# A change to a kernel

A Trainium2 kernel in Tile for eight cores. Each change is traced through the code before it is run; then its result is given, and at the end why.

## The inputs

From the reference program:

~~~python
kernel_name = 'mk_sandwich_d1_jaxref_r4_60825c'
~~~

The reference program's inputs, by name, type and shape, before any split over the cores:

~~~text
L0_attn_hidden_states: bfloat16 [4, 1024, 512]
L0_attn_Wq: bfloat16 [2048, 512]
L0_attn_bq: bfloat16 [2048]
L0_attn_Wk: bfloat16 [512, 512]
L0_attn_bk: bfloat16 [512]
L0_attn_Wv: bfloat16 [512, 512]
L0_attn_bv: bfloat16 [512]
L0_attn_Wo: bfloat16 [512, 2048]
L0_ffn_gate_w: bfloat16 [32, 512]
L0_ffn_bias_corr: bfloat16 [32]
L0_ffn_up_w: bfloat16 [32, 256, 512]
L0_ffn_down_w: bfloat16 [32, 512, 256]
L0_ffn_shared_up_w: bfloat16 [1024, 512]
L0_ffn_shared_down_w: bfloat16 [512, 1024]
~~~

## The kernel

This version passes the check below.

~~~python
import contextlib
import numpy as np
import concourse.bass as bass
import concourse.tile as tile
from concourse import mybir
from concourse.libnrt import PhysicalAddress, get_dma_mask_from_physical, logical_to_physical_core_id
F = mybir.dt.float32
B = mybir.dt.bfloat16
U32 = mybir.dt.uint32
A = mybir.AluOpType
AF = mybir.ActivationFunctionType
X = mybir.AxisListType.X
PSUM = bass.MemoryType.PSUM
POOL = mybir.EngineType.Pool
GROUPS = [list(range(8))]
PAD = -(2.0 ** 99)
HIT = -(2.0 ** 100)
def input_shard_spec():
    c8 = ("core_a", "core_b", "hbm")
    return {
        "L0_attn_hidden_states": (("core_a", "core_b"), "hbm", None),
        "L0_attn_Wq": (c8, None),
        "L0_attn_Wo": (None, c8),
        "L0_ffn_up_w": (c8, None, None),
        "L0_ffn_down_w": (c8, None, None),
        "L0_ffn_shared_up_w": (c8, None),
        "L0_ffn_shared_down_w": (None, c8),
    }
def _phys(arm, rank):
    return logical_to_physical_core_id(arm.logical - arm.logical % 8 + rank)
def _mask(arm, src, dst):
    return get_dma_mask_from_physical(_phys(arm, src), _phys(arm, dst))
def _send(cc, arm, dst_rank, out_ap, in_ap, sem):
    pa = PhysicalAddress.from_phys(_phys(arm, dst_rank))
    cc.remote_dma(out_ap, in_ap, remote_sem=sem, pid=pa.pnc, routing_id=pa.rid,
                  dma_engine_mask=_mask(arm, arm.logical % 8, dst_rank))
def _constants():
    p = np.arange(128)
    e, rt = p // 32, p % 32
    c = {}
    c["ident"] = np.eye(128)
    c["tri"] = (p[:, None] <= p[None, :])
    same = e[:, None] == e[None, :]
    c["pre"] = same & (rt[:, None] < rt[None, :])
    c["inc"] = same & (rt[:, None] <= rt[None, :])
    c["iota"] = np.tile(np.arange(256)[None, :], (128, 1))
    c["row"] = np.stack([512 * (rt // 4) + 256 * (rt % 4 // 2), rt % 2], 1)
    cb = np.concatenate([np.asarray(v, np.float32) for v in c.values()], 1)
    cols, off = {}, 0
    for k, v in c.items():
        cols[k] = (off, v.shape[1])
        off += v.shape[1]
    f = {}
    f["slot"] = p[:, None] + 128 * np.arange(2)[None, :]
    f["trash"] = 3840.0 + p[:, None] + 128 * (np.arange(8)[None, :] % 2)
    cf = np.concatenate([np.asarray(v, np.float32) for v in f.values()], 1)
    off = 0
    for k, v in f.items():
        cols[k] = (off, v.shape[1])
        off += v.shape[1]
    return cb, cf, cols
def kernel(tc, ins, outs):
    import ml_dtypes
    nc = tc.nc
    V = nc.vector
    i = {k[3:]: v[tuple(slice(None) for _ in v.shape)] for k, v in ins.items()}
    out = outs[0][:, :, :]
    xin = i["attn_hidden_states"]
    cb_, cf_, ccol = _constants()
    ctb = nc.inline_tensor(cb_.astype(ml_dtypes.bfloat16), name="ctb")
    ctf = nc.inline_tensor(cf_, name="ctf")
    xg = nc.dram_tensor("xg", [4096, 512], B)
    dense = nc.dram_tensor("dense", [4096 + 256, 512], B)
    with contextlib.ExitStack() as st:
        sb = st.enter_context(tc.tile_pool(name="sb", bufs=1))
        wk = st.enter_context(tc.tile_pool(name="wk", bufs=2))
        ps = st.enter_context(tc.tile_pool(name="ps", bufs=1, space=PSUM))
        def trp():
            return ps.tile([128, 8, 128], B, name="tr", tag="mm", bufs=4)
        def mmp(shape):
            return ps.tile(shape, F, name="mm", tag="mm", bufs=4)
        def pair(which):
            return ps.tile([128, 2, 512], F, name="pr" + which, tag="pr" + which)
        def after(dma, ins):
            tc.add_manual_dep(dma.ins, ins.ins.name,
                              mybir.DependencyInfo(mybir.DependencyClass.Sync, mybir.DependencyReason.DATA),
                              reason="the send takes the DMA engines first")
        def transpose8(blocks, dst, eng):
            tp = trp()
            for n, b_ in enumerate(blocks):
                nc.tensor.transpose(tp[:, n, :], b_, ident)
            n = len(blocks)
            if eng == "a":
                nc.scalar.copy(dst, tp[:, 0:n, :])
            else:
                V.tensor_copy(dst, tp[:, 0:n, :])
        nc.scalar.preload_act_table_set("natural_log_exp_and_others")
        x = sb.tile([128, 4, 512], B, name="x")
        cst = sb.tile([128, cb_.shape[1]], B, name="cst")
        csf = sb.tile([128, cf_.shape[1]], F, name="csf")
        early = sb.tile([128, 16384], B, name="early", tag="FIN")
        def part_of(o, cnt, pat=None, **kw):
            ap = early[:, o:o + cnt]
            return ap.rearrange(pat, **kw) if pat else ap
        xnT = part_of(0, 2048, "p (a f) -> p a f", a=4)
        wkvn = part_of(2048, 4096, "p (n a f) -> p n a f", n=2, a=4)
        wkv = part_of(6144, 4096, "p (n a f) -> p n a f", n=2, a=4)
        wqs = part_of(10240, 1024)
        won = part_of(11264, 1024, "p (a f) -> p a f", a=4)
        sun = part_of(12288, 512)
        sdn = part_of(12800, 512, "p (a f) -> p a f", a=4)
        wqn = part_of(13312, 1024, "p (a f) -> p a f", a=2)
        xT = part_of(14336, 2048, "p (t a f) -> p t a f", t=4, a=4)
        eun = sb.tile([128, 4, 2, 512], B, name="eun", tag="HS")
        edn = sb.tile([128, 4, 4, 256], B, name="edn", tag="YE")
        ld = nc.sync.dma_start
        la = nc.scalar.dma_start
        for t in range(4):
            ld(out=x[:, t, :], in_=xin[0, t * 128:(t + 1) * 128, :])
        la(out=cst[:], in_=ctb[:])
        la(out=wqn, in_=i["attn_Wq"].rearrange("(h p) c -> p h c", p=128))
        gwn = sb.tile([32, 512], B, name="gwn")
        la(out=gwn[:], in_=i["ffn_gate_w"])
        ld(out=wkvn[:, 0], in_=i["attn_Wk"].rearrange("(j p) c -> p j c", p=128))
        ld(out=wkvn[:, 1], in_=i["attn_Wv"].rearrange("(j p) c -> p j c", p=128))
        brow = sb.tile([2, 1024], B, name="brow")
        nc.gpsimd.memset(brow[:, 0:512], 1.0)
        bqn = sb.tile([16, 128], B, name="bqn")
        gbr = sb.tile([1, 32], B, name="gbr")
        nc.gpsimd.dma_start(out=brow[0:1, 0:512], in_=i["attn_bk"].unsqueeze(0))
        nc.gpsimd.dma_start(out=brow[0:1, 512:1024], in_=i["attn_bv"].unsqueeze(0))
        ld(out=won, in_=i["attn_Wo"].rearrange("(o p) e -> p o e", p=128))
        ld(out=sun, in_=i["ffn_shared_up_w"])
        ld(out=sdn, in_=i["ffn_shared_down_w"].rearrange("(o p) e -> p o e", p=128))
        nc.gpsimd.dma_start(out=bqn[:], in_=i["attn_bq"].rearrange("(h d) -> h d", d=128))
        nc.gpsimd.dma_start(out=gbr[:], in_=i["ffn_bias_corr"].unsqueeze(0))
        nc.gpsimd.dma_start(out=csf[:], in_=ctf[:])
        zero = sb.tile([128, 544], B, name="zero")
        nc.gpsimd.memset(zero[:], 0.0)
        def C(name):
            o, n = ccol[name]
            return (csf if name in ("slot", "trash") else cst)[:, o:o + n]
        ident = C("ident")
        iota = C("iota")
        ones = sb.tile([128, 128], B, name="ones")
        V.memset(ones[:], 1.0)
        def const(v, name):
            t_ = sb.tile([128, 1], F, name=name)
            V.memset(t_[:], v)
            return t_
        eps5, eps6, neg1 = const(1e-5, "eps5"), const(1e-6, "eps6"), const(-1.0, "neg1")
        def ln_stats(src, name):
            s6 = wk.tile([128, 6], F, name=name + "6", tag="s6")
            V.bn_stats(s6[:], src)
            mv = wk.tile([128, 2], F, name=name + "mv", tag="mv")
            V.bn_aggr(mv[:], s6[:])
            rs = wk.tile([128, 1], F, name=name + "rs", tag="rs")
            nc.scalar.activation(rs[:], mv[:, 1:2], AF.Ln, bias=eps5[:])
            nc.scalar.activation(rs[:], rs[:], AF.Exp, scale=-0.5)
            return mv, rs
        xn = sb.tile([128, 4, 512], B, name="xn", tag="N")
        def ln1(t):
            mv, rs = ln_stats(x[:, t, :], f"l1{t}")
            V.tensor_scalar(xn[:, t, :], x[:, t, :], mv[:, 0:1], rs[:], A.subtract, A.mult)
            transpose8([xn[:, t, cc * 128:cc * 128 + 128] for cc in range(4)],
                       xnT[:, :, t * 128:t * 128 + 128], "a")
        big = sb.tile([128, 16384], B, name="big", tag="BIG")
        sqT = big[:, 0:8192].rearrange("p (h f) -> p h f", h=16)
        wqT = big[:, 8192:16384].rearrange("p (h c f) -> p h c f", h=16, c=4)
        for t in range(4):
            transpose8([x[:, t, cc * 128:cc * 128 + 128] for cc in range(4)], xT[:, t], "a")
        ln1(0)
        transpose8([wqn[:, h, cc * 128:cc * 128 + 128] for h in range(2) for cc in range(4)],
                   wqs.rearrange("p (h f) -> p h f", f=128), "v")
        wqd = big[:, 8192:16384].rearrange("p (r f) -> p r f", r=8)
        with tc.collective(replica_groups=GROUPS, shared_outs=[wqd], sems=1, stream="wq") as cc_:
            (s0,) = cc_.sems
            inc = cc_.remote_dma_broadcast_einops(wqd, wqs, remote_sem=s0, repeat="R p f -> S p R f")
            wq_sent = cc_.last_trigger
            cc_.wait_inc(s0, inc, acquire=[wqd])
        after(ld(out=eun[:], in_=i["ffn_up_w"].rearrange("e (h p) d -> p e h d", p=128)), wq_sent)
        after(ld(out=edn[:], in_=i["ffn_down_w"].rearrange("e (o p) h -> p e o h", p=128)), wq_sent)
        for t in range(1, 4):
            ln1(t)
        wkT, wvT = wkv[:, 0], wkv[:, 1]
        for n, wT in ((0, wkT), (1, wvT)):
            for a in range(2):
                transpose8([wkvn[:, n, j, cc * 128:cc * 128 + 128] for cc in (2 * a, 2 * a + 1) for j in range(4)],
                           wT[:, 2 * a:2 * a + 2, :], "av"[a])
        gwp = trp()
        for cc in range(4):
            nc.tensor.transpose(gwp[:, cc, 0:32], gwn[:, cc * 128:cc * 128 + 128], ident[0:32, 0:32])
        gwT = sb.tile([128, 4, 32], B, name="gwT")
        V.tensor_copy(gwT[:], gwp[:, 0:4, 0:32])
        bvp = mmp([128, 512])
        nc.tensor.matmul(bvp[:], lhsT=ones[0:1, :], rhs=brow[0:1, 512:1024], start=True, stop=True)
        bvb = sb.tile([128, 4, 128], F, name="bvb")
        nc.scalar.copy(bvb[:].rearrange("p g e -> p (g e)"), bvp[:])
        sk = sb.tile([128, 4, 512], B, name="sk", tag="S")
        vx = sb.tile([128, 4, 4, 129], B, name="vx", tag="T")
        nc.gpsimd.memset(vx[:, :, :, 128:129], 1.0)
        for t in range(4):
            kp = mmp([128, 512])
            for cc in range(4):
                nc.tensor.matmul(kp[:], lhsT=xnT[:, cc, t * 128:t * 128 + 128], rhs=wkT[:, cc, :], start=cc == 0, stop=False)
            nc.tensor.matmul(kp[:], lhsT=ones[0:2, :], rhs=brow[:, 0:512], start=False, stop=True)
            ek = wk.tile([128, 512], B, name="ek", tag="em")
            nc.scalar.activation(ek[:], kp[:], AF.Exp, bias=neg1[:])
            V.scalar_tensor_tensor(out=sk[:, t, :], in0=ek[:], scalar=1.0, in1=kp[:], op0=A.min, op1=A.max)
            vp = mmp([128, 512])
            for cc in range(4):
                nc.tensor.matmul(vp[:], lhsT=xnT[:, cc, t * 128:t * 128 + 128], rhs=wvT[:, cc, :], start=cc == 0, stop=cc == 3)
            V.tensor_tensor(vx[:, t, :, 0:128], vp[:].rearrange("p (g e) -> p g e", g=4), bvb[:], A.add)
        kvs = sb.tile([128, 516], B, name="kvs")
        for g2 in range(2):
            kvp = mmp([128, 2, 129])
            for gg in range(2):
                g = g2 * 2 + gg
                for t in range(4):
                    nc.tensor.matmul(kvp[:, gg, :], lhsT=sk[:, t, g * 128:g * 128 + 128], rhs=vx[:, t, g, :], start=t == 0, stop=t == 3)
            if g2:
                V.tensor_copy(kvs[:, g2 * 258:g2 * 258 + 258], kvp[:].rearrange("p g e -> p (g e)"))
            else:
                nc.scalar.copy(kvs[:, g2 * 258:g2 * 258 + 258], kvp[:].rearrange("p g e -> p (g e)"))
        kvr = sb.tile([128, 516], B, name="kvr")
        with tc.collective(replica_groups=GROUPS, shared_outs=[kvr[:]], sems=1, stream="kv") as cc_:
            (s0,) = cc_.sems
            for arm in tc.SwitchCoreId([POOL], n=128):
                r_ = arm.logical % 8
                _send(cc_, arm, r_ ^ 1, kvr[:], kvs[:], s0)
                cc_.wait_inc(s0, _mask(arm, r_ ^ 1, r_).bit_count(), acquire=[kvr[:]])
        wst = sb.tile([128, 8, 1152], B, name="wst", tag="WO")
        sst = sb.tile([128, 8, 1024], B, name="sst")
        wos = sb.tile([128, 1152], B, name="wos")
        sos = sb.tile([128, 1024], B, name="sos")
        transpose8([won[:, ob, h * 128:h * 128 + 128] for h in range(2) for ob in range(4)],
                   wos[:, 0:1024].rearrange("p (h f) -> p h f", f=128), "v")
        transpose8([sun[:, cc * 128:cc * 128 + 128] for cc in range(4)] + [sdn[:, ob, :] for ob in range(4)],
                   sos[:].rearrange("p (h f) -> p h f", f=128), "a")
        wgp = mmp([128, 2, 32])
        for h in range(2):
            for ob in range(4):
                nc.tensor.matmul(wgp[:, h, :], lhsT=won[:, ob, h * 128:h * 128 + 128], rhs=gwT[:, ob, :], start=ob == 0, stop=ob == 3)
        wgo = wos[:, 1024:1152].rearrange("p (h a f) -> p h a f", h=2, a=2)
        V.tensor_copy(wgo[:, :, 0, :], wgp[:])
        V.tensor_tensor(wgo[:, :, 1, :], wgp[:], wgo[:, :, 0, :], A.subtract)
        with tc.collective(replica_groups=GROUPS, shared_outs=[wst[:]], sems=1, stream="wo") as cc_:
            (s0,) = cc_.sems
            inc = cc_.remote_dma_broadcast_einops(wst[:], wos[:], remote_sem=s0, repeat="R p f -> S p R f")
            cc_.wait_inc(s0, inc, acquire=[wst[:]])
        with tc.collective(replica_groups=GROUPS, shared_outs=[sst[:]], sems=1, stream="sh") as cc_:
            (s0,) = cc_.sems
            inc = cc_.remote_dma_broadcast_einops(sst[:], sos[:], remote_sem=s0, repeat="R p f -> S p R f")
            wo_sent = cc_.last_trigger
            cc_.wait_inc(s0, inc, acquire=[sst[:]])
        dflat = dense[:, :].rearrange("(a b) c -> a (b c)", b=34).rearrange("a (n f) -> a n f", n=32)
        for n in range(4):
            after(ld(out=dflat[:, 8 * n:8 * n + 8, :], in_=zero[:].unsqueeze(1).broadcast_to([128, 8, 544])), wo_sent)
        def woT(h):
            return wst[:, h // 2, (h % 2) * 512:(h % 2) * 512 + 512]
        def wg(h):
            return wst[:, h // 2, 1024 + (h % 2) * 64:1024 + (h % 2) * 64 + 64]
        def suT(hb, cc):
            return sst[:, hb, cc * 128:cc * 128 + 128]
        def sdT(hb):
            return sst[:, hb, 512:1024]
        bqp = trp()
        nc.tensor.transpose(bqp[:, 0, 0:16], bqn[:], ident[0:16, 0:16])
        bq = sb.tile([128, 16], F, name="bq")
        bq1 = sb.tile([128, 16], F, name="bq1")
        V.tensor_copy(bq[:], bqp[:, 0, 0:16])
        V.tensor_scalar(bq1[:], bq[:], 1.0, None, A.add)
        kv = sb.tile([128, 4, 129], B, name="kv")
        ksb = sb.tile([128, 4, 128], B, name="ksb")
        def qhead(h):
            qp = mmp([128, 512])
            for cc in range(4):
                nc.tensor.matmul(qp[:], lhsT=wqT[:, h, cc, :], rhs=xnT[:, cc, :], start=cc == 0, stop=cc == 3)
            eq = wk.tile([128, 512], B, name="eq", tag="eq", bufs=3)
            nc.scalar.activation(eq[:], qp[:], AF.Exp, bias=bq[:, h:h + 1])
            em = wk.tile([128, 512], B, name="em", tag="em")
            V.tensor_scalar(em[:], eq[:], 1.0, None, A.min)
            V.scalar_tensor_tensor(out=sqT[:, h, :], in0=qp[:], scalar=bq1[:, h:h + 1], in1=em[:], op0=A.add, op1=A.max)
        rr = {}
        def norm(j):
            np_ = pair("n")
            for a in range(2):
                nc.tensor.matmul(np_[:, a, :], lhsT=ksb[:, j // 2, :], rhs=sqT[:, 2 * j + a, :], start=True, stop=True)
            r = rr[j] = wk.tile([128, 2, 512], F, name="r", tag="r")
            nc.scalar.activation(r[:], np_[:], AF.Ln, bias=eps6[:])
            nc.scalar.activation(r[:], r[:], AF.Exp, scale=-1.0)
        def attend(j):
            ap_ = pair("a")
            for a in range(2):
                nc.tensor.matmul(ap_[:, a, :], lhsT=kv[:, j // 2, 0:128], rhs=sqT[:, 2 * j + a, :], start=True, stop=True)
            V.tensor_tensor(sqT[:, 2 * j:2 * j + 2, :], ap_[:], rr[j][:], A.mult)
        AHEAD = 1
        for j in range(8 + AHEAD + 1):
            if j == AHEAD:
                V.tensor_tensor(kv[:].rearrange("p g e -> p (g e)"), kvs[:], kvr[:], A.add)
                V.tensor_copy(ksb[:], kv[:, :, 128:129].broadcast_to([128, 4, 128]))
            if j < 8:
                qhead(2 * j)
                qhead(2 * j + 1)
            if AHEAD <= j < 8 + AHEAD:
                norm(j - AHEAD)
            if j > AHEAD:
                attend(j - AHEAD - 1)
        gbp = mmp([128, 2, 32])
        nc.tensor.matmul(gbp[:, 0, :], lhsT=ones[0:1, :], rhs=gbr[:], start=True, stop=True)
        for cc in range(4):
            nc.tensor.matmul(gbp[:, 1, :], lhsT=ones[:], rhs=gwT[:, cc, :], start=cc == 0, stop=cc == 3)
        gbg = sb.tile([128, 2, 32], F, name="gbg")
        V.tensor_copy(gbg[:], gbp[:])
        gb, gsum = gbg[:, 0, :], gbg[:, 1, :]
        lxp = mmp([128, 4, 32])
        lx = sb.tile([128, 4, 32], F, name="lx")
        for t in range(4):
            for cc in range(4):
                nc.tensor.matmul(lxp[:, t, :], lhsT=xT[:, t, cc, :], rhs=gwT[:, cc, :], start=cc == 0, stop=cc == 3)
        V.tensor_copy(lx[:], lxp[:])
        x1 = sb.tile([128, 4, 512], F, name="x1")
        x1n = sb.tile([128, 4, 512], B, name="x1n", tag="S")
        x1T = sb.tile([128, 4, 512], B, name="x1T", tag="T")
        mall = sb.tile([128, 32, 4], B, name="mall")
        wall = sb.tile([128, 32, 4], B, name="wall")
        gsp = sb.tile([128, 4, 12], F, name="gsp")
        mkp = sb.tile([128, 4, 36], F, name="mkp")
        m8 = sb.tile([128, 2, 4, 8], F, name="m8")
        nc.gpsimd.memset(gsp[:], PAD)
        nc.gpsimd.memset(mkp[:], PAD)
        cs = sb.tile([128, 4], F, name="cs")
        xgp = xg[:, :].rearrange("(r h p b) c -> h r p (b c)", r=8, h=2, b=2)
        zps = {}
        def proj(t):
            zps[t] = pair("na"[t % 2])
            for h in range(16):
                at = sqT[:, h, t * 128:t * 128 + 128]
                nc.tensor.matmul(zps[t][:, 0, :], lhsT=at, rhs=woT(h), start=h == 0, stop=h == 15)
                last = nc.tensor.matmul(zps[t][:, 1, 0:64], lhsT=at, rhs=wg(h), start=h == 0, stop=h == 15)
            return last
        def norms(t):
            zp, lz = zps[t][:, 0, :], zps[t][:, 1, 0:64]
            u = x1[:, t, :]
            st_ = {}
            def stats(src, k):
                s6 = wk.tile([128, 6], F, name=f"s6{k}{t}", tag="s6")
                V.bn_stats(s6[:], src)
                yield
                mv = wk.tile([128, 2], F, name=f"mv{k}{t}", tag="mv" + k)
                V.bn_aggr(mv[:], s6[:])
                rs = wk.tile([128, 1], F, name=f"rs{k}{t}", tag="rs" + k)
                nc.scalar.activation(rs[:], mv[:, 1:2], AF.Ln, bias=eps5[:])
                nc.scalar.activation(rs[:], rs[:], AF.Exp, scale=-0.5)
                st_[k] = mv, rs
                yield
            yield from stats(zp, "a")
            mv, rs = st_["a"]
            V.scalar_tensor_tensor(out=u, in0=zp, scalar=rs[:], in1=x[:, t, :], op0=A.mult, op1=A.add)
            yield
            yield from stats(u, "b")
            mv2, rs2 = st_["b"]
            lg = wk.tile([128, 32], F, name="lg", tag="lg")
            V.scalar_tensor_tensor(out=lg[:], in0=lz[:, 0:32], scalar=rs[:], in1=lx[:, t, :], op0=A.mult, op1=A.add)
            yield
            V.scalar_tensor_tensor(out=lg[:], in0=lz[:, 32:64], scalar=rs[:], in1=lg[:], op0=A.mult, op1=A.add)
            yield
            V.scalar_tensor_tensor(out=lg[:], in0=gsum, scalar=mv2[:, 0:1], in1=lg[:], op0=A.mult, op1=A.subtract)
            nc.scalar.activation(exs[:, t, :], lg[:], AF.Exp, scale=rs2[:])
            yield
            nr = wk.tile([128, 1], F, name="nr", tag="nr")
            V.scalar_tensor_tensor(out=nr[:], in0=mv2[:, 0:1], scalar=-1.0, in1=rs2[:], op0=A.mult, op1=A.mult)
            nc.scalar.activation(x1n[:, t, :], u, AF.Identity, scale=rs2[:], bias=nr[:])
            yield
            V.tensor_tensor(cs[:, t:t + 1], mv[:, 0:1], rs[:], A.mult)
            yield
        def route(t):
            ex = exs[:, t, :]
            sc = wk.tile([128, 32], F, name="sc", tag="sc")
            V.tensor_scalar(ex, ex, 1.0, None, A.add)
            yield
            V.reciprocal(sc[:], ex)
            yield
            scc = wk.tile([128, 32], F, name="scc", tag="scc")
            V.tensor_tensor(scc[:], sc[:], gb, A.add)
            yield
            v4 = scc[:].rearrange("p (g k) -> p g k", k=4)
            mx = wk.tile([128, 8, 2], F, name="mx", tag="mx")
            sm = wk.tile([128, 8, 2], F, name="sm", tag="sm")
            V.tensor_tensor(mx[:], v4[:, :, 0:2], v4[:, :, 2:4], A.max)
            V.tensor_tensor(sm[:], v4[:, :, 0:2], v4[:, :, 2:4], A.add)
            yield
            ga = wk.tile([128, 8], F, name="ga", tag="ga")
            gm = wk.tile([128, 8], F, name="gm", tag="gm")
            V.tensor_tensor(ga[:], mx[:, :, 0], mx[:, :, 1], A.add)
            V.tensor_tensor(gm[:], sm[:, :, 0], sm[:, :, 1], A.max)
            yield
            V.tensor_tensor(gsp[:, t, 0:8], ga[:], gm[:], A.max)
            yield
            V.max(m8[:, 0, t, :], gsp[:, t, :])
            yield
            V.memset(m8[:, 0, t, 4:8], PAD)
            yield
            gr = wk.tile([128, 12], F, name="gr", tag="gr")
            V.match_replace(gr[:], m8[:, 0, t, :], gsp[:, t, :], HIT)
            yield
            V.scalar_tensor_tensor(out=mkp[:, t, 0:32].rearrange("p (g k) -> p g k", k=4),
                                   in0=gr[:, 0:8].unsqueeze(2).broadcast_to([128, 8, 4]), scalar=HIT,
                                   in1=v4, op0=A.is_equal, op1=A.mult)
            yield
            V.max(m8[:, 1, t, :], mkp[:, t, :])
            yield
            V.memset(m8[:, 1, t, 4:8], PAD)
            yield
            mr = wk.tile([128, 36], F, name="mr", tag="mr")
            V.match_replace(mr[:], m8[:, 1, t, :], mkp[:, t, :], HIT)
            yield
            w = wk.tile([128, 32], F, name="w", tag="w")
            ss = wk.tile([128, 2], F, name="ss", tag="ss")
            V.scalar_tensor_tensor(out=w[:], in0=mr[:, 0:32], scalar=HIT, in1=sc[:], op0=A.is_equal, op1=A.mult, accum_out=ss[:, 0:1])
            V.tensor_scalar(mall[:, :, t], mr[:, 0:32], HIT, None, A.is_equal)
            yield
            V.tensor_scalar(ss[:, 0:1], ss[:, 0:1], 1e-20, None, A.add)
            yield
            V.reciprocal(ss[:, 1:2], ss[:, 0:1])
            yield
            V.tensor_scalar(wall[:, :, t], w[:], ss[:, 1:2], 2.5, A.mult, A.mult)
            yield
        def together(*gens):
            gens = list(gens)
            while gens:
                for g in list(gens):
                    if next(g, gens) is gens:
                        gens.remove(g)
        def spread(a):
            with tc.collective(replica_groups=GROUPS, shared_outs=[xg[:, :]], sems=1, stream=f"xg{a}") as cc_:
                (s0,) = cc_.sems
                inc = cc_.remote_dma_broadcast_einops(xgp[a], x1n[:, 2 * a:2 * a + 2, :].rearrange("p t c -> p (t c)"), remote_sem=s0,
                                                      repeat="R p f -> S R p f", exact_deps=True)
                cc_.wait_inc(s0, inc, acquire=[xgp[a]])
        exs = sb.tile([128, 4, 32], F, name="exs")
        euT = sb.tile([128, 4, 2, 4, 128], B, name="euT")
        edT = sb.tile([128, 4, 2, 512], B, name="edT")
        xx = sb.tile([128, 8192], B, name="xx", tag="WO")
        xe = xx[:, 0:4096].rearrange("p (s f) -> p s f", s=8)
        xeT = xx[:, 4096:8192].rearrange("p (e c f) -> p e c f", e=4, c=4)
        hs = sb.tile([128, 8, 512], B, name="hs", tag="HS")
        def blocks(n):
            e = n // 2
            tp = trp()
            if n % 2 == 0:
                src = [eun[:, e, hb, cc * 128:cc * 128 + 128] for hb in range(2) for cc in range(4)]
                dst = euT[:, e, :, :, :].rearrange("p h c f -> p (h c) f")
            else:
                src = [edn[:, e, ob, hb * 128:hb * 128 + 128] for hb in range(2) for ob in range(4)]
                dst = edT[:, e, :, :].rearrange("p h (o f) -> p (h o) f", f=128)
            for k, b_ in enumerate(src):
                nc.tensor.transpose(tp[:, k, :], b_, ident)
            return lambda: nc.scalar.copy(dst, tp[:])
        def share_up(hb):
            up = mmp([128, 512])
            for cc in range(4):
                nc.tensor.matmul(up[:], lhsT=suT(hb, cc), rhs=x1T[:, cc, :], start=cc == 0, stop=cc == 3)
            rl = wk.tile([128, 512], B, name="rl2", tag="em")
            nc.scalar.activation(rl[:], up[:], AF.Relu)
            V.scalar_tensor_tensor(out=hs[:, hb, :], in0=up[:], scalar=0.0, in1=rl[:], op0=A.max, op1=A.mult)
        st.enter_context(tc.manual_schedule(engines={mybir.EngineType.PE, mybir.EngineType.Activation, mybir.EngineType.DVE}))
        proj(0)
        proj(1)
        together(norms(0))
        proj(2)
        together(norms(1), route(0))
        spread(0)
        proj(3)
        together(norms(2), route(1))
        cp_ = [blocks(n) for n in range(4)]
        n3, r2 = norms(3), route(2)
        for _ in range(3):
            next(n3)
            next(r2)
        cp_[0]()
        together(n3, r2)
        spread(1)
        cp_[1]()
        cp_.append(blocks(4))
        cp_[2]()
        cp_.append(blocks(5))
        cp_[3]()
        cp_.append(blocks(6))
        cp_[4]()
        cp_.append(blocks(7))
        cp_[5]()
        together(route(3))
        cwp = mmp([128, 2, 128])
        nc.tensor.matmul(cwp[:, 0, :], lhsT=mall[:].rearrange("p e t -> p (e t)"), rhs=C("tri"), start=True, stop=True)
        nc.tensor.matmul(cwp[:, 1, :], lhsT=wall[:].rearrange("p e t -> p (e t)"), rhs=ident, start=True, stop=True)
        cw = sb.tile([128, 2, 128], B, name="cw")
        V.tensor_copy(cw[:], cwp[:])
        win = sb.tile([128, 2, 128], B, name="win")
        with tc.collective(replica_groups=GROUPS, shared_outs=[win[:]], sems=1, stream="wt") as cc_:
            (s0,) = cc_.sems
            inc = cc_.remote_dma_broadcast_einops(win[:].rearrange("p a f -> p (a f)"), cw[:].rearrange("p a f -> p (a f)"), remote_sem=s0,
                                                  rearrange="R (S e t) f -> S (e R t) f", sizes=dict(e=4, t=4))
            cc_.wait_inc(s0, inc, acquire=[win[:]])
        cp_[6]()
        cp_[7]()
        for t in range(4):
            transpose8([x1n[:, t, cc * 128:cc * 128 + 128] for cc in range(4)], x1T[:, :, t * 128:t * 128 + 128], "a")
        cin, wsl = win[:, 0, :], win[:, 1, :]
        cpp = mmp([128, 2])
        nc.tensor.matmul(cpp[:, 0:1], lhsT=C("pre"), rhs=cin[:, 127:128], start=True, stop=True)
        nc.tensor.matmul(cpp[:, 1:2], lhsT=C("inc"), rhs=cin[:, 127:128], start=True, stop=True)
        cpi = sb.tile([128, 2], F, name="cpi")
        V.tensor_copy(cpi[:], cpp[:])
        oa = sb.tile([128, 256], B, name="oa")
        oh = sb.tile([128, 256], B, name="oh")
        cpb = sb.tile([128, 128], B, name="cpb")
        nc.scalar.activation(cpb[:], ones[:], AF.Copy, scale=cpi[:, 0:1])
        V.tensor_scalar(oa[:], iota, cpi[:, 1:2], None, A.is_ge)
        V.scalar_tensor_tensor(out=oh[:], in0=iota, scalar=cpi[:, 0:1], in1=oa[:], op0=A.is_ge, op1=A.subtract)
        il = sb.tile([128, 8], F, name="il")
        rowf = sb.tile([128, 8], F, name="rowf")
        gidx = sb.tile([128, 8], U32, name="gidx")
        def ohs(s):
            e, hf = s // 2, s % 2
            return oh[32 * e:32 * e + 32, hf * 128:hf * 128 + 128], slice(32 * e, 32 * e + 32)
        for s in range(8):
            l_, pr = ohs(s)
            gp = mmp([128, 130])
            tp_ = (pr.start, 0)
            nc.tensor.matmul(gp[:, 0:128], lhsT=l_, rhs=cin[pr, :], start=True, stop=False, tile_position=tp_)
            nc.tensor.matmul(gp[:, 0:128], lhsT=l_, rhs=cpb[pr, :], start=False, stop=True, tile_position=tp_)
            nc.tensor.matmul(gp[:, 128:130], lhsT=l_, rhs=C("row")[pr, :], start=True, stop=True, tile_position=tp_)
            j1 = wk.tile([128, 128], B, name="j1", tag="j1")
            V.tensor_scalar(j1[:], gp[:, 0:128], C("slot")[:, s % 2:s % 2 + 1], 0.0, A.is_le, A.add, accum_out=il[:, s:s + 1])
            V.tensor_scalar(rowf[:, s:s + 1], il[:, s:s + 1], 2.0, gp[:, 128:129], A.mult, A.add)
            V.tensor_tensor(gidx[:, s:s + 1], rowf[:, s:s + 1], gp[:, 129:130], A.add)
            nc.gpsimd.indirect_dma_start(out=xe[:, s, :], out_offset=None, in_=xg[:, :],
                                         in_offset=bass.IndirectOffsetOnAxis(ap=gidx[:, s:s + 1], axis=0))
        share_up(0)
        share_up(1)
        ws = sb.tile([128, 8], F, name="ws")
        for e in range(4):
            gq = mmp([128, 2, 128])
            for hf in range(2):
                s = 2 * e + hf
                l_, pr = ohs(s)
                nc.tensor.matmul(gq[:, hf, :], lhsT=l_, rhs=wsl[pr, :], start=True, stop=True, tile_position=(pr.start, 0))
                j2 = wk.tile([128, 128], F, name="j2", tag="j2")
                V.scalar_tensor_tensor(out=j2[:], in0=iota[:, 0:128], scalar=il[:, s:s + 1], in1=gq[:, hf, :], op0=A.is_equal, op1=A.mult, accum_out=ws[:, s:s + 1])
        inv = sb.tile([128, 8], F, name="inv")
        sidx = sb.tile([128, 8], U32, name="sidx")
        V.tensor_scalar(inv[:], il[:], 128.0, None, A.is_ge)
        V.tensor_tensor(inv[:], inv[:], C("trash"), A.mult)
        V.tensor_tensor(sidx[:], inv[:], gidx[:], A.add)
        share_up(2)
        ht = sb.tile([128, 4, 2, 256], B, name="ht", tag="N")
        ye = sb.tile([128, 8, 512], B, name="ye", tag="YE")
        def fetch(e):
            for hf in range(2):
                transpose8([xe[:, e * 2 + hf, cc * 128:cc * 128 + 128] for cc in range(4)],
                           xeT[:, e, :, hf * 128:hf * 128 + 128], "va"[hf])
        def up_e(e):
            hp = mmp([128, 2, 256])
            for hb in range(2):
                for cc in range(4):
                    nc.tensor.matmul(hp[:, hb, :], lhsT=euT[:, e, hb, cc, :], rhs=xeT[:, e, cc, :], start=cc == 0, stop=cc == 3)
            rl = wk.tile([128, 2, 256], B, name="rl", tag="em")
            nc.scalar.activation(rl[:], hp[:], AF.Relu)
            V.scalar_tensor_tensor(out=ht[:, e, :, :], in0=hp[:], scalar=0.0, in1=rl[:], op0=A.max, op1=A.mult)
        def down_e(e):
            yp = pair("na"[e % 2])
            first = None
            for hf in range(2):
                s = e * 2 + hf
                for hb in range(2):
                    nc.tensor.matmul(yp[:, hf, :], lhsT=ht[:, e, hb, hf * 128:hf * 128 + 128], rhs=edT[:, e, hb, :], start=hb == 0, stop=hb == 1)
                nc.scalar.activation(ye[:, s, :], yp[:, hf, :], AF.Copy, scale=ws[:, s:s + 1])
                sc_ = nc.gpsimd.indirect_dma_start(out=dense[:, :], out_offset=bass.IndirectOffsetOnAxis(ap=sidx[:, s:s + 1], axis=0),
                                                   in_=ye[:, s, :], in_offset=None, compute_op=A.add)
                if hf:
                    tc.declare_no_dep(sc_.ins, first.ins, reason="the two halves of an expert hold different tokens")
                first = sc_
        fetch(0)
        share_up(3)
        up_e(0)
        fetch(1)
        share_up(4)
        up_e(1)
        down_e(0)
        fetch(2)
        share_up(5)
        up_e(2)
        down_e(1)
        fetch(3)
        share_up(6)
        up_e(3)
        down_e(2)
        share_up(7)
        down_e(3)
        spp = [pair("n"), pair("a")]
        sps = []
        for t in range(4):
            sp = spp[t // 2][:, t % 2, :]
            for hb in range(8):
                nc.tensor.matmul(sp, lhsT=hs[:, hb, t * 128:t * 128 + 128], rhs=sdT(hb), start=hb == 0, stop=False)
            sps.append(sp)
        part = sb.tile([128, 2, 8, 1024], B, name="part", tag="BIG")
        dv = dense[0:4096, :].rearrange("(s h p b) c -> h s p (b c)", s=8, h=2, b=2)
        with tc.collective(replica_groups=GROUPS, shared_outs=[part[:]], sems=2, stream="rs") as cc_:
            for a in range(2):
                inc = cc_.remote_dma_broadcast_einops(part[:, a], dv[a], remote_sem=cc_.sems[a], rearrange="R S p f -> S p R f")
                cc_.wait_inc(cc_.sems[a], inc, acquire=[part[:, a]])
        fin = early[:].rearrange("p (r f) -> p r f", r=8)
        ov = out.rearrange("b s c -> (b s) c").rearrange("(r t p) c -> t p r c", t=4, p=128)
        with tc.collective(replica_groups=GROUPS, shared_outs=[fin[:, 1:8, :]], sems=4, stream="out") as cc_:
            for t in range(4):
                sp = sps[t]
                for r_ in range(8):
                    nc.tensor.matmul(sp, lhsT=ident, rhs=part[:, t // 2, r_, (t % 2) * 512:(t % 2) * 512 + 512], start=False, stop=r_ == 7)
                mv, rs = ln_stats(sp, f"l4{t}")
                nm = wk.tile([128, 1], F, name="nm", tag="nm")
                V.tensor_tensor(nm[:], mv[:, 0:1], rs[:], A.mult)
                zz = wk.tile([128, 512], F, name="zz", tag="r")
                V.scalar_tensor_tensor(out=zz[:], in0=sp, scalar=rs[:], in1=x1[:, t, :], op0=A.mult, op1=A.add)
                V.scalar_tensor_tensor(out=nm[:], in0=nm[:], scalar=-1.0, in1=cs[:, t:t + 1], op0=A.mult, op1=A.subtract)
                cols = slice(t * 512, t * 512 + 512)
                nc.scalar.activation(fin[:, 0, cols], zz[:], AF.Identity, bias=nm[:])
                for arm in tc.SwitchCoreId([POOL], n=128):
                    r_ = arm.logical % 8
                    if r_:
                        _send(cc_, arm, 0, fin[:, r_, cols], fin[:, 0, cols], cc_.sems[t])
                    else:
                        if t == 0:
                            cc_.wait_entry_barrier(synchronizes=[fin[:, 1:8, :]])
                        cc_.wait_inc(cc_.sems[t], sum(_mask(arm, k, 0).bit_count() for k in range(1, 8)), acquire=[fin[:, 1:8, cols]])
                nc.sync.dma_start(out=ov[t], in_=fin[:, :, cols])
~~~

## The check

Each version is built for the chip and then run in the instruction-level simulator with its race detector on. The run must end, and the outputs must be finite and agree with the reference within bounds. A version can fail by a data race, a semaphore race, a deadlock, NaN or inf, wrong values, a read of memory that it has not written, or a refusal by the build. The simulator fills memory that was never written with NaN and refuses most reads of bytes that still belong to an earlier tile. Tile gives a tile its slot at its first write; tiles of one tag take their slots in the order in which the code first writes them, while other ready work may be reordered; a deadlock over slots is found when the kernel is built.

## Change 1, to the kernel above

~~~diff
--- before.py
+++ after.py
@@ -505,7 +505,9 @@
         cp_[6]()
         cp_[7]()
         for t in range(4):
-            transpose8([x1n[:, t, cc * 128:cc * 128 + 128] for cc in range(4)], x1T[:, :, t * 128:t * 128 + 128], "a")
+            transpose8([x1n[:, t, cc * 128:cc * 128 + 128] for cc in range(4)], x1T[:, :, t * 128:t * 128 + 128], "av"[t % 2])
+        share_up(0)
+        share_up(1)
         cin, wsl = win[:, 0, :], win[:, 1, :]
         cpp = mmp([128, 2])
         nc.tensor.matmul(cpp[:, 0:1], lhsT=C("pre"), rhs=cin[:, 127:128], start=True, stop=True)
@@ -537,17 +539,14 @@
             V.tensor_tensor(gidx[:, s:s + 1], rowf[:, s:s + 1], gp[:, 129:130], A.add)
             nc.gpsimd.indirect_dma_start(out=xe[:, s, :], out_offset=None, in_=xg[:, :],
                                          in_offset=bass.IndirectOffsetOnAxis(ap=gidx[:, s:s + 1], axis=0))
-        share_up(0)
-        share_up(1)
         ws = sb.tile([128, 8], F, name="ws")
-        for e in range(4):
-            gq = mmp([128, 2, 128])
-            for hf in range(2):
-                s = 2 * e + hf
-                l_, pr = ohs(s)
-                nc.tensor.matmul(gq[:, hf, :], lhsT=l_, rhs=wsl[pr, :], start=True, stop=True, tile_position=(pr.start, 0))
-                j2 = wk.tile([128, 128], F, name="j2", tag="j2")
-                V.scalar_tensor_tensor(out=j2[:], in0=iota[:, 0:128], scalar=il[:, s:s + 1], in1=gq[:, hf, :], op0=A.is_equal, op1=A.mult, accum_out=ws[:, s:s + 1])
+        gq = pair("n")[:].rearrange("p a (b f) -> p (a b) f", f=128)
+        for s in range(8):
+            l_, pr = ohs(s)
+            nc.tensor.matmul(gq[:, s, :], lhsT=l_, rhs=wsl[pr, :], start=True, stop=True, tile_position=(pr.start, 0))
+        for s in range(8):
+            j2 = wk.tile([128, 128], F, name="j2", tag="j2")
+            V.scalar_tensor_tensor(out=j2[:], in0=iota[:, 0:128], scalar=il[:, s:s + 1], in1=gq[:, s, :], op0=A.is_equal, op1=A.mult, accum_out=ws[:, s:s + 1])
         inv = sb.tile([128, 8], F, name="inv")
         sidx = sb.tile([128, 8], U32, name="sidx")
         V.tensor_scalar(inv[:], il[:], 128.0, None, A.is_ge)
@@ -569,7 +568,7 @@
             nc.scalar.activation(rl[:], hp[:], AF.Relu)
             V.scalar_tensor_tensor(out=ht[:, e, :, :], in0=hp[:], scalar=0.0, in1=rl[:], op0=A.max, op1=A.mult)
         def down_e(e):
-            yp = pair("na"[e % 2])
+            yp = pair("an"[e % 2])
             first = None
             for hf in range(2):
                 s = e * 2 + hf
@@ -582,29 +581,26 @@
                     tc.declare_no_dep(sc_.ins, first.ins, reason="the two halves of an expert hold different tokens")
                 first = sc_
         fetch(0)
-        share_up(3)
         up_e(0)
         fetch(1)
-        share_up(4)
         up_e(1)
         down_e(0)
         fetch(2)
-        share_up(5)
         up_e(2)
         down_e(1)
         fetch(3)
-        share_up(6)
         up_e(3)
         down_e(2)
-        share_up(7)
+        share_up(3)
         down_e(3)
-        spp = [pair("n"), pair("a")]
+        for hb in range(4, 8):
+            share_up(hb)
         sps = []
         for t in range(4):
-            sp = spp[t // 2][:, t % 2, :]
+            sp = mmp([128, 512])
             for hb in range(8):
-                nc.tensor.matmul(sp, lhsT=hs[:, hb, t * 128:t * 128 + 128], rhs=sdT(hb), start=hb == 0, stop=False)
-            sps.append(sp)
+                nc.tensor.matmul(sp[:], lhsT=hs[:, hb, t * 128:t * 128 + 128], rhs=sdT(hb), start=hb == 0, stop=False)
+            sps.append(sp[:])
         part = sb.tile([128, 2, 8, 1024], B, name="part", tag="BIG")
         dv = dense[0:4096, :].rearrange("(s h p b) c -> h s p (b c)", s=8, h=2, b=2)
         with tc.collective(replica_groups=GROUPS, shared_outs=[part[:]], sems=2, stream="rs") as cc_:
~~~

### Trace

1. The diff, hunk by hunk.
 - The four x1n transposes evacuate with `"av"[t % 2]`: DVE takes t=1 and t=3. Buffers: mm tiles (tag "mm", 4 slots), x1T.
 - `share_up(0)` and `share_up(1)` move from after the gather loop to before `cpp`. Buffers: mm, `rl2` (tag "em", 2 slots), hs (tag "HS").
 - The gate loop replaces four `mmp([128, 2, 128])` tiles by one `pair("n")` viewed as `[128, 8, 128]`. All eight matmuls come first, then eight DVE reductions into ws. Tag "prn", 2 banks.
 - `down_e` uses `"an"[e % 2]`: tags pra, prn, pra, prn.
 - `share_up(3)` moves after `down_e(2)`; `share_up(4..7)` move after `down_e(3)`.
 - The shared-expert accumulators become four `mmp([128, 512])` tiles instead of halves of two pairs.

2. DVE evacuation of x1T. `V.tensor_copy(dst, tp[:, 0:n, :])` reads bf16 from PSUM, at element-aligned addresses, and writes bf16 to SBUF. DVE may read PSUM, and the one tensor input is within its limit. For t=1 the destination is columns 128:256 of each of four x1T chunks, the same region that ACT wrote before. share_up(0) reads `x1T[:, cc, :]`, covering all four t, and comes after all four copies in code order. Closed: the copies on both engines are tracked accesses.

3. Early share_up. Does anything it reads appear later? `suT` reads sst, filled by the "sh" collective long before; x1T is filled by step 2. `hs` shares tag "HS" with eun, whose last readers are the transposes in `blocks(6)`, called before `together(route(3))`. The first hs write is the DVE instruction of share_up(0), after those PE instructions in order, so the slot wait is met by earlier work. Under the manual schedule PE, ACT and DVE run in code order; share_up waits on no `win`, so it cannot sit on the weight exchange. Closed.

4. mm slots at this point: cp_[6]() and cp_[7]() have drained the two block tiles, and cwp is read by `V.tensor_copy(cw[:], cwp[:])`. Four transpose tiles and two `up` tiles then rotate through 4 slots, each drained by an ACT or DVE instruction issued before the next need. share_up's tile is read by `nc.scalar.activation(rl[:], up[:], AF.Relu)` and then by the DVE product, whose in0 is PSUM and in1 SBUF. Closed.

5. The slot of gq. `pair("n")` was previously zps[0] and zps[2]. The last readers of zps[2] are in norms(2): `stats(zp, "a")`, the x1 update and the two lg lines. All are issued well before the gather loop. The tile is [128, 2, 512] fp32, 4 KiB per partition, two banks. Viewed through "p a (b f) -> p (a b) f" with f=128, s=0..3 occupy bank 0 at bytes 0, 512, 1024, 1536, and s=4..7 occupy bank 1. No output crosses a bank. Every slice is written before `in1=gq[:, s, :]` reads it. Space and slots close.

6. Flags of the eight matmuls. Each has start=True and stop=True, so s=1 clears the written-bits of bank 0 after s=0 wrote it. Does that harm s=0? The Trainium skill's PSUM page says such a clear touches bits, not data, and no later matmul accumulates in these columns. Closed: the flags alone leave all four values of the bank intact.

7. Which part of the array each matmul uses. `ohs(s)` returns `oh[32 * e:32 * e + 32, ...]` with e = s // 2, and the call passes `tile_position=(pr.start, 0)`:
 - s=0: row tile 0, bank 0, columns 0:128.
 - s=1: row tile 0, bank 0, columns 128:256.
 - s=2: row tile 32, bank 0, columns 256:384.
 - s=3: row tile 32, bank 0, columns 384:512.
 - s=4, 5: row tile 64, bank 1.
 - s=6, 7: row tile 96, bank 1.
 So bank 0 takes outputs from row tiles 0 and 32, and bank 1 from row tiles 64 and 96. All outputs cover 128 partitions, hence all four quadrants in each case.

8. Does anything order s=1 before s=2? The loop is
 `for s in range(8): ... nc.tensor.matmul(gq[:, s, :], lhsT=l_, rhs=wsl[pr, :], ...)`
 with no other engine's instruction between. The inputs oh and win were ready long before, since the gp matmuls already used `l_` and `cin`. The first DVE read comes in the second loop, so no read separates the pair either. Only the PE queue lies between them. The Trainium skill's TensorE page describes row tiles as running concurrently, with starts about 4 ns apart and completion in program order; for N=128 each streams for tens of nanoseconds. Thus s=2 streams into bank 0 while s=1 is still writing it. Completing in order does not keep them from being in the bank at the same time.

9. Are simultaneous writes to disjoint columns allowed? The Trainium skill's PSUM page states that different row tiles cannot access the same PSUM bank at the same time, that software must synchronise them, and that two such TensorE writes into one bank and quadrant raise the collision error. Disjoint columns do not help: each bank in a partition is one RAM. Tile's tracker gives two TensorE instructions queue order only, which is enough except across row tiles. That is exactly this case, and the diff adds no wait.

10. Contrast with the removed code: each e had its own `gq = mmp([128, 2, 128])`, whose two matmuls both used tile position (32e, 0). Two live tiles never shared a bank, so row tiles 0 and 32 landed in different banks. The remaining `gp` tile likewise holds one s only. The merge removed that separation; s=5 to s=6 repeats the conflict in bank 1.

11. The DVE part of that hunk. j2 rotates over 2 slots on one engine. The s=0 read of bank 0 follows the bank's matmuls by dependency, and ws column s gets one accumulator write before down_e reads `ws[:, s:s + 1]`. No fault here.

12. `"an"` in down_e. e=0 takes "a", last held by zps[3], whose readers norms(3) are done. e=1 takes "n", last held by gq, whose readers are the eight reductions issued earlier. e=2 and e=3 follow the ACT copies of e=0 and e=1. In down_e, ht is K=128, so no row tiles are mixed. Closed.

13. The final accumulators. sp for t=0..3 takes all four mm slots and keeps them open with `stop=False`. The last earlier mm user is share_up(7), drained by its DVE product. After the four there is no further mmp or trp call, so no later tile needs a slot. Each [128, 512] fp32 fills one whole bank, so the start=True at hb=0 clears only its own bits, and the `part` matmuls finish each group. hs rows 0..7 are all written before: 0, 1, 2 early, 3 after down_e(2), 4..7 before the loop. No deadlock and no lost sum.

14. Weighing. Slots, order of first writes, weights and the accumulators all close. The one fault is in the gate matmuls: two row tiles write one PSUM bank back to back with no wait, at s=1/s=2 and again at s=5/s=6. It depends on no rare schedule, because PE issues them adjacently with ready inputs. The forecast is a PSUM bank conflict reported as a data race; the remaining doubt is whether the check models row-tile overlap on PE.

Verdict before the run: it fails with a data race (chance of passing: 12 in 100).

### Result

The version failed with a data race.

~~~text
concourse.bass_interp.WorkerRaceCondition: Worker process crashed during simulation: 1 (exit code 1), 2 (exit code 1), 3 (exit code 1), 4 (exit code 1), 5 (exit code 1), 6 (exit code 1), 7 (exit code 1), 8 (exit code 1)
Worker 1 raised bass_rust.PsumBankConflict: PSUM bank conflict (core 0): PE WRITE(prn_1573) and the earlier PE WRITE(prn_1573) both use PSUM bank 4, partitions 0-31, and nothing orders them: the earlier instruction is PE instruction #1034 and engine PE is only synchronized with PE instructions through #1006. PSUM collision: two Tensor Engine matmuls from different row tiles (stationary operands at SBUF partitions 0 and 32, tiling mode 32x128) write the same PSUM bank quadrant (partitions 0-127 and 0-127) without ordering. The PE array runs different row tiles of one tiling mode concurrently; o [cut]
Prior Instruction I-1575 :  PE Matmult out=[dt.float32@prn_1573_set+128:[[1024, 128], [1, 128]]] in=[dt.bfloat16@win_1422_set+128:[[256, 32], [1, 128]], dt.bfloat16@oh_1476_set+128:[[256, 32], [1, 128]]] start_tensor_calc=True stop_tensor_calc=True tile_size=(32, 128) tile_position=(0, 0) ldweights=False  layer=timed_kernel
Current Instruction I-1576 :  PE Matmult out=[dt.float32@prn_1573_set+256:[[1024, 128], [1, 128]]] in=[dt.bfloat16@win_1422_set+8320:[[256, 32], [1, 128]], dt.bfloat16@oh_1476_set+8192:[[256, 32], [1, 128]]] start_tensor_calc=True stop_tensor_calc=True tile_size=(32, 128) tile_position=(32, 0) ldweights=False  layer=timed_kernel
Prior Instruction Traceback:
File "kernel.py", line 546, in kernel
nc.tensor.matmul(gq[:, s, :], lhsT=l_, rhs=wsl[pr, :], start=True, stop=True, tile_position=(pr.start, 0))
~~~

## Trying a fix

Steps 7 to 9 found this: I-1575, at `prn_1573` +128 from row tile 0, is s=1; I-1576, at +256 from row tile 32, is s=2; both write bank 4 unordered. Each expert needs its own bank, s=6 included, and the idle `pair("a")` supplies two more.

~~~diff
--- before.py
+++ after.py
@@ -541,11 +541,11 @@
                                          in_offset=bass.IndirectOffsetOnAxis(ap=gidx[:, s:s + 1], axis=0))
         ws = sb.tile([128, 8], F, name="ws")
-        gq = pair("n")[:].rearrange("p a (b f) -> p (a b) f", f=128)
+        gq = [q_[:, a, b:b + 128] for q_ in (pair("n"), pair("a")) for a in range(2) for b in (0, 128)]
         for s in range(8):
             l_, pr = ohs(s)
-            nc.tensor.matmul(gq[:, s, :], lhsT=l_, rhs=wsl[pr, :], start=True, stop=True, tile_position=(pr.start, 0))
+            nc.tensor.matmul(gq[s], lhsT=l_, rhs=wsl[pr, :], start=True, stop=True, tile_position=(pr.start, 0))
         for s in range(8):
             j2 = wk.tile([128, 128], F, name="j2", tag="j2")
-            V.scalar_tensor_tensor(out=j2[:], in0=iota[:, 0:128], scalar=il[:, s:s + 1], in1=gq[:, s, :], op0=A.is_equal, op1=A.mult, accum_out=ws[:, s:s + 1])
+            V.scalar_tensor_tensor(out=j2[:], in0=iota[:, 0:128], scalar=il[:, s:s + 1], in1=gq[s], op0=A.is_equal, op1=A.mult, accum_out=ws[:, s:s + 1])
         inv = sb.tile([128, 8], F, name="inv")
         sidx = sb.tile([128, 8], U32, name="sidx")
~~~

Experts 0 to 3 now write four different banks, each from one row tile, so no bank mixes row tiles without a wait. PSUM stays at eight banks: four mm, two prn, two pra. The new risk is the pra slot: norms(3) has finished with zps[3] earlier in code order, and down_e(0) takes the slot after the reductions, which wait only on earlier work. A second fault hidden behind the first remains possible, but the later hunks close on reading. Chance of passing: 90 in 100.

The patched version passed the check.

The pass confirms that one bank per expert removes the conflict, at both boundaries; the patched version was not run on a chip. The patch cures the fault and adds no wait between matmuls. It gives up nothing of the change: `down_e(0)` must now wait for the reductions to release `pra`, but it already read `ht`, which DVE writes after them. No other place needs mending. The remaining hunks passed together, none tested alone.

## Why change 1 failed

Different row tiles of one tiling mode must not write one bank and quadrant unordered, and queue order does not suffice: the rule is that of the PSUM page cited in step 9. Before the change, each expert's own `mmp([128, 2, 128])` kept the row tiles in separate banks. A chip would be harmed: the same page reports error 1004 for such writes at 4 or more fp32 columns per matmul, and these write 128.

The trace in hindsight. The forecast of the trace was right, and steps 7 to 9 decided it. The doubt left in step 14, whether the check models row-tile overlap on PE, is settled: it does. The repeat at s=5/s=6 was not reached by the failing run; the patched version lacks it, since e=2 and e=3 get separate banks. The patched version leaves the transposes, the moved `share_up` calls, the tags of `down_e` and the `mmp` accumulators as the change made them, and its pass agrees with steps 2 to 4, 12 and 13, though it tests none of them alone.

To carry over. When small matmuls of one tiling mode with different `tile_position` rows are merged into one PSUM tile, compute the bank and the 32-partition quadrants of each output slice and check that no quadrant of a bank gets two row tiles without a wait or an explicit drain between them; separate columns and PE queue order do not suffice.
